# Reordering of the attention phase's start-up on ScalarE, VectorE and TensorE, with spare mixer semaphores removed

A Trainium2 kernel in raw Bass, reviewed for correctness before it was run.

## The reference

~~~python
import numpy as np
import jax
import jax.numpy as jnp
def _softmax(x, axis=-1):
    return jax.nn.softmax(x, axis=axis)
def _gelu(x):
    return jax.nn.gelu(x, approximate=True)
def _silu(x):
    return jax.nn.silu(x)
def _sigmoid(x):
    return jax.nn.sigmoid(x)
def _layernorm(x, axis=-1, eps=1e-05):
    m = jnp.mean(x, axis=axis, keepdims=True)
    v = jnp.var(x, axis=axis, keepdims=True)
    return (x - m) / jnp.sqrt(v + eps)
def _scatter_add(tgt, idx, src, axis=0):
    return tgt.at[idx].add(src)
def _segment_sum(src, seg, n):
    return jax.ops.segment_sum(src, seg, n)
kernel_name = 'mk_decoder_postln_d1_seqx_r8_cbb2b7'
def setup_inputs(seed: int=0):
    np.random.seed(seed)
    _w = jnp.asarray
    def _rec_inputs():
        import jax
        import jax.numpy as jnp
        _rk = jax.random.key(seed)
        x = 7.22e-05 + 1 * jax.random.normal(jax.random.fold_in(_rk, 1), (32, 128, 128), jnp.float32)
        _lenS = 128 - jax.random.randint(jax.random.fold_in(_rk, 7), (32,), 0, max(1, 128 // 4) + 1, jnp.int32)
        _lenS2 = 128 - jax.random.randint(jax.random.fold_in(_rk, 8), (32,), 0, max(1, 128 // 4) + 1, jnp.int32)
        _ctx_1024P = jax.random.normal(jax.random.fold_in(_rk, 11), (32, 16, 128), jnp.float32)
        _ctx_1024c = jax.random.dirichlet(jax.random.fold_in(_rk, 511), 0.3 * jnp.ones((16,), jnp.float32), (32, 128))
        _ctx_1024t = jnp.einsum('bsk,bkd->bsd', _ctx_1024c, _ctx_1024P)
        _ctx_1024t = _ctx_1024t * jax.lax.rsqrt(jnp.mean(jnp.square(_ctx_1024t)) + 1e-12) * 0.953939
        ctx_1024 = 4.13588e-05 + 0.999923 * (_ctx_1024t + 0.3 * jax.random.normal(jax.random.fold_in(_rk, 611), (32, 128, 128), jnp.float32))
        _validS = jnp.arange(128)[None, :] < _lenS[:, None]
        _validS2 = jnp.arange(128)[None, :] < _lenS2[:, None]
        _causal = jnp.tril(jnp.ones((128, 128), dtype=bool))
        mask_Bx1xSxS2_bk1 = jnp.broadcast_to(_validS2[:, None, None, :], (32, 1, 128, 128))
        return (x, ctx_1024, mask_Bx1xSxS2_bk1)
    x, ctx_1024, mask_Bx1xSxS2_bk1 = _rec_inputs()
    def _L0_attn_setup():
        import jax, jax.numpy as jnp
        import numpy as np
        import math
        D_MODEL = 128
        D_STATE = 128
        EXPAND = 2
        HEADDIM = 64
        NGROUPS = 1
        ROPE_FRACTION = 0.5
        A_FLOOR = 0.0001
        D_INNER = EXPAND * D_MODEL
        NHEADS = D_INNER // HEADDIM
        SPLIT = int(D_STATE * ROPE_FRACTION)
        R = SPLIT // 2
        D_IN_PROJ = 2 * D_INNER + 2 * D_STATE * NGROUPS + 3 * NHEADS + R
        BATCH = 1
        SEQLEN = 128
        def _mamba3_forward(u, w_in, w_out, dt_bias, D):
            b, l, _ = u.shape
            proj = u @ w_in.T
            sizes = [D_INNER, D_INNER, D_STATE * NGROUPS, D_STATE * NGROUPS, NHEADS, NHEADS, NHEADS, R]
            idx = np.cumsum(sizes)[:-1]
            z, x, B, C, dd_dt, dd_A, trap, angles = jnp.split(proj, idx, axis=-1)
            A = jnp.minimum(-jax.nn.softplus(dd_A), -A_FLOOR)
            dt = jax.nn.softplus(dd_dt + dt_bias)
            tr = jax.nn.sigmoid(trap)
            theta = jnp.cumsum(jnp.tanh(angles)[:, :, None, :] * dt[..., None] * jnp.pi, axis=1)
            x_h = x.reshape(b, l, NHEADS, HEADDIM)
            z_h = z.reshape(b, l, NHEADS, HEADDIM)
            B_h = B.reshape(b, l, NGROUPS, D_STATE)[:, :, 0, :]
            C_h = C.reshape(b, l, NGROUPS, D_STATE)[:, :, 0, :]
            def step(carry, inp):
                sr, si, px = carry
                dt_t, A_t, tr_t, th, bt, ct, xt = inp
                alpha = jnp.exp(A_t * dt_t)[:, :, None, None]
                beta = ((1.0 - tr_t) * dt_t)[:, :, None, None] * alpha
                gamma = (tr_t * dt_t)[:, :, None, None]
                base = bt[:, None, None, :] * (px[..., None] * beta + xt[..., None] * gamma)
                rc = jnp.cos(th)[:, :, None, :]
                rs = jnp.sin(th)[:, :, None, :]
                sr = sr * alpha + jnp.concatenate([base[..., :R] * rc, base[..., R:]], axis=-1)
                si = si * alpha + base[..., :R] * rs
                ctb = ct[:, None, None, :]
                y = jnp.sum((sr[..., :R] * rc + si * rs) * ctb[..., :R], axis=-1) + jnp.sum(sr[..., R:] * ctb[..., R:], axis=-1)
                return ((sr, si, xt), y)
            sr0 = jnp.zeros((b, NHEADS, HEADDIM, D_STATE), u.dtype)
            si0 = jnp.zeros((b, NHEADS, HEADDIM, R), u.dtype)
            px0 = jnp.zeros((b, NHEADS, HEADDIM), u.dtype)
            xs = (jnp.moveaxis(dt, 1, 0), jnp.moveaxis(A, 1, 0), jnp.moveaxis(tr, 1, 0), jnp.moveaxis(theta, 1, 0), jnp.moveaxis(B_h, 1, 0), jnp.moveaxis(C_h, 1, 0), jnp.moveaxis(x_h, 1, 0))
            _, ys = jax.lax.scan(step, (sr0, si0, px0), xs)
            y = jnp.moveaxis(ys, 0, 1) + D[None, None, :, None] * x_h
            out = y * jax.nn.silu(z_h)
            return out.reshape(b, l, D_INNER) @ w_out.T
        key = jax.random.key(seed)
        k0, k1, k2, k3 = jax.random.split(key, 4)
        u = jax.random.normal(k0, (BATCH, SEQLEN, D_MODEL), jnp.float32)
        w_in = jax.random.normal(k1, (D_IN_PROJ, D_MODEL), jnp.float32) * D_MODEL ** (-0.5)
        w_out = jax.random.normal(k2, (D_MODEL, D_INNER), jnp.float32) * D_INNER ** (-0.5)
        dt = jnp.exp(jax.random.uniform(k3, (NHEADS,), jnp.float32) * (math.log(0.1) - math.log(0.001)) + math.log(0.001))
        dt = jnp.maximum(dt, 0.0001)
        dt_bias = dt + jnp.log(-jnp.expm1(-dt))
        D = jnp.ones((NHEADS,), jnp.float32)
        return {'u': u, 'w_in': w_in, 'w_out': w_out, 'dt_bias': dt_bias, 'D': D}
    _L0_attn_all = _L0_attn_setup()
    _L0_attn_in = {k: v for k, v in _L0_attn_all.items() if k in ('w_in', 'w_out', 'dt_bias', 'D')}
    del _L0_attn_all
    def _L0_xattn_setup():
        import jax, jax.numpy as jnp
        import numpy as np
        B, S, D, H = (4, 256, 128, 16)
        HD = D // H
        key = jax.random.key(seed)
        ks = jax.random.split(key, 12)
        scale = 1.0 / np.sqrt(D)
        inp = {'queries': jax.random.normal(ks[0], (B, S, D), jnp.float32), 'keys': jax.random.normal(ks[1], (B, S, D), jnp.float32), 'values': jax.random.normal(ks[2], (B, S, D), jnp.float32), 'mask': jax.random.randint(ks[3], (B, 1, S, S), 0, 2).astype(bool), 'Wq': jax.random.normal(ks[4], (D, D), jnp.float32) * scale, 'bq': jnp.zeros((D,), jnp.float32), 'Wk': jax.random.normal(ks[5], (D, D), jnp.float32) * scale, 'bk': jnp.zeros((D,), jnp.float32), 'Wv': jax.random.normal(ks[6], (D, D), jnp.float32) * scale, 'bv': jnp.zeros((D,), jnp.float32), 'Wo': jax.random.normal(ks[7], (D, D), jnp.float32) * scale, 'bo': jnp.zeros((D,), jnp.float32)}
        return inp
    _L0_xattn_all = _L0_xattn_setup()
    _L0_xattn_in = {k: v for k, v in _L0_xattn_all.items() if k in ('Wq', 'bq', 'Wk', 'bk', 'Wv', 'bv', 'Wo', 'bo')}
    del _L0_xattn_all
    def _L0_ffn_setup():
        import jax, jax.numpy as jnp
        import numpy as np
        E = 16
        K = 4
        NG = 4
        TG = 2
        SCALE = 2.5
        NORM_TOPK = True
        H = 128
        I = 64
        SH_I = I * 2
        B, S = (2, 256)
        key = jax.random.key(seed)
        ks = jax.random.split(key, 9)
        def w(k, shape, fan_in):
            return jax.random.normal(k, shape, jnp.float32) * (1.0 / np.sqrt(fan_in))
        return {'hidden_states': jax.random.normal(ks[0], (B, S, H), jnp.float32), 'gate_w': w(ks[1], (E, H), H), 'gate_bias': jnp.zeros((E,), jnp.float32), 'Wg': w(ks[2], (E, I, H), H), 'Wu': w(ks[3], (E, I, H), H), 'Wd': w(ks[4], (E, H, I), I), 'Ws_g': w(ks[5], (SH_I, H), H), 'Ws_u': w(ks[6], (SH_I, H), H), 'Ws_d': w(ks[7], (H, SH_I), SH_I)}
    _L0_ffn_all = _L0_ffn_setup()
    _L0_ffn_in = {k: v for k, v in _L0_ffn_all.items() if k in ('gate_w', 'gate_bias', 'Wg', 'Wu', 'Wd', 'Ws_g', 'Ws_u', 'Ws_d')}
    del _L0_ffn_all
    return {'x': x, 'ctx_1024': ctx_1024, 'mask_Bx1xSxS2_bk1': mask_Bx1xSxS2_bk1, 'L0_attn_w_in': _L0_attn_in['w_in'], 'L0_attn_w_out': _L0_attn_in['w_out'], 'L0_attn_dt_bias': _L0_attn_in['dt_bias'], 'L0_attn_D': _L0_attn_in['D'], 'L0_xattn_Wq': _L0_xattn_in['Wq'], 'L0_xattn_bq': _L0_xattn_in['bq'], 'L0_xattn_Wk': _L0_xattn_in['Wk'], 'L0_xattn_bk': _L0_xattn_in['bk'], 'L0_xattn_Wv': _L0_xattn_in['Wv'], 'L0_xattn_bv': _L0_xattn_in['bv'], 'L0_xattn_Wo': _L0_xattn_in['Wo'], 'L0_xattn_bo': _L0_xattn_in['bo'], 'L0_ffn_gate_w': _L0_ffn_in['gate_w'], 'L0_ffn_gate_bias': _L0_ffn_in['gate_bias'], 'L0_ffn_Wg': _L0_ffn_in['Wg'], 'L0_ffn_Wu': _L0_ffn_in['Wu'], 'L0_ffn_Wd': _L0_ffn_in['Wd'], 'L0_ffn_Ws_g': _L0_ffn_in['Ws_g'], 'L0_ffn_Ws_u': _L0_ffn_in['Ws_u'], 'L0_ffn_Ws_d': _L0_ffn_in['Ws_d']}
def reference(x, ctx_1024, mask_Bx1xSxS2_bk1, L0_attn_w_in, L0_attn_w_out, L0_attn_dt_bias, L0_attn_D, L0_xattn_Wq, L0_xattn_bq, L0_xattn_Wk, L0_xattn_bk, L0_xattn_Wv, L0_xattn_bv, L0_xattn_Wo, L0_xattn_bo, L0_ffn_gate_w, L0_ffn_gate_bias, L0_ffn_Wg, L0_ffn_Wu, L0_ffn_Wd, L0_ffn_Ws_g, L0_ffn_Ws_u, L0_ffn_Ws_d):
    import jax
    import jax.numpy as jnp
    def _L0_attn_ref(u, w_in, w_out, dt_bias, D):
        import jax, jax.numpy as jnp
        import numpy as np
        import math
        D_MODEL = 128
        D_STATE = 128
        EXPAND = 2
        HEADDIM = 64
        NGROUPS = 1
        ROPE_FRACTION = 0.5
        A_FLOOR = 0.0001
        D_INNER = EXPAND * D_MODEL
        NHEADS = D_INNER // HEADDIM
        SPLIT = int(D_STATE * ROPE_FRACTION)
        R = SPLIT // 2
        D_IN_PROJ = 2 * D_INNER + 2 * D_STATE * NGROUPS + 3 * NHEADS + R
        BATCH = 1
        SEQLEN = 128
        def _mamba3_forward(u, w_in, w_out, dt_bias, D):
            b, l, _ = u.shape
            proj = u @ w_in.T
            sizes = [D_INNER, D_INNER, D_STATE * NGROUPS, D_STATE * NGROUPS, NHEADS, NHEADS, NHEADS, R]
            idx = np.cumsum(sizes)[:-1]
            z, x, B, C, dd_dt, dd_A, trap, angles = jnp.split(proj, idx, axis=-1)
            A = jnp.minimum(-jax.nn.softplus(dd_A), -A_FLOOR)
            dt = jax.nn.softplus(dd_dt + dt_bias)
            tr = jax.nn.sigmoid(trap)
            theta = jnp.cumsum(jnp.tanh(angles)[:, :, None, :] * dt[..., None] * jnp.pi, axis=1)
            x_h = x.reshape(b, l, NHEADS, HEADDIM)
            z_h = z.reshape(b, l, NHEADS, HEADDIM)
            B_h = B.reshape(b, l, NGROUPS, D_STATE)[:, :, 0, :]
            C_h = C.reshape(b, l, NGROUPS, D_STATE)[:, :, 0, :]
            def step(carry, inp):
                sr, si, px = carry
                dt_t, A_t, tr_t, th, bt, ct, xt = inp
                alpha = jnp.exp(A_t * dt_t)[:, :, None, None]
                beta = ((1.0 - tr_t) * dt_t)[:, :, None, None] * alpha
                gamma = (tr_t * dt_t)[:, :, None, None]
                base = bt[:, None, None, :] * (px[..., None] * beta + xt[..., None] * gamma)
                rc = jnp.cos(th)[:, :, None, :]
                rs = jnp.sin(th)[:, :, None, :]
                sr = sr * alpha + jnp.concatenate([base[..., :R] * rc, base[..., R:]], axis=-1)
                si = si * alpha + base[..., :R] * rs
                ctb = ct[:, None, None, :]
                y = jnp.sum((sr[..., :R] * rc + si * rs) * ctb[..., :R], axis=-1) + jnp.sum(sr[..., R:] * ctb[..., R:], axis=-1)
                return ((sr, si, xt), y)
            sr0 = jnp.zeros((b, NHEADS, HEADDIM, D_STATE), u.dtype)
            si0 = jnp.zeros((b, NHEADS, HEADDIM, R), u.dtype)
            px0 = jnp.zeros((b, NHEADS, HEADDIM), u.dtype)
            xs = (jnp.moveaxis(dt, 1, 0), jnp.moveaxis(A, 1, 0), jnp.moveaxis(tr, 1, 0), jnp.moveaxis(theta, 1, 0), jnp.moveaxis(B_h, 1, 0), jnp.moveaxis(C_h, 1, 0), jnp.moveaxis(x_h, 1, 0))
            _, ys = jax.lax.scan(step, (sr0, si0, px0), xs)
            y = jnp.moveaxis(ys, 0, 1) + D[None, None, :, None] * x_h
            out = y * jax.nn.silu(z_h)
            return out.reshape(b, l, D_INNER) @ w_out.T
        return _mamba3_forward(u, w_in, w_out, dt_bias, D)
    def _L0_xattn_ref(queries, keys, values, mask, Wq, bq, Wk, bk, Wv, bv, Wo, bo):
        import jax, jax.numpy as jnp
        import numpy as np
        B, S, D, H = (4, 256, 128, 16)
        HD = D // H
        b, sq, d = queries.shape
        def split_heads(x):
            return x.reshape(b, x.shape[1], H, HD).transpose(0, 2, 1, 3)
        q = split_heads(queries @ Wq + bq)
        k = split_heads(keys @ Wk + bk)
        v = split_heads(values @ Wv + bv)
        scores = jnp.einsum('bhqd,bhkd->bhqk', q, k) / jnp.sqrt(jnp.float32(HD))
        scores = jnp.where(mask, jnp.float32(-1000000000000000.0), scores)
        attn = jax.nn.softmax(scores, axis=-1)
        ctx = jnp.einsum('bhqk,bhkd->bhqd', attn, v)
        ctx = ctx.transpose(0, 2, 1, 3).reshape(b, sq, d)
        return ctx @ Wo + bo
    def _L0_ffn_ref(hidden_states, gate_w, gate_bias, Wg, Wu, Wd, Ws_g, Ws_u, Ws_d):
        import jax, jax.numpy as jnp
        import numpy as np
        E = 16
        K = 4
        NG = 4
        TG = 2
        SCALE = 2.5
        NORM_TOPK = True
        H = 128
        I = 64
        SH_I = I * 2
        B, S = (2, 256)
        x = hidden_states
        b, s, h = x.shape
        n = b * s
        xf = x.reshape(n, h)
        logits = xf @ gate_w.T
        scores = jax.nn.sigmoid(logits)
        sfc = scores + gate_bias
        epg = E // NG
        grp = sfc.reshape(n, NG, epg)
        g_scores = jax.lax.top_k(grp, 2)[0].sum(-1)
        _, gidx = jax.lax.top_k(g_scores, TG)
        gmask = jax.nn.one_hot(gidx, NG, dtype=sfc.dtype).sum(1)
        emask = jnp.repeat(gmask, epg, axis=1)
        masked = jnp.where(emask > 0, sfc, -jnp.inf)
        _, topk_idx = jax.lax.top_k(masked, K)
        topk_w = jnp.take_along_axis(scores, topk_idx, axis=1)
        if K > 1 and NORM_TOPK:
            topk_w = topk_w / (topk_w.sum(-1, keepdims=True) + 1e-20)
        topk_w = topk_w * SCALE
        cw = (jax.nn.one_hot(topk_idx, E, dtype=topk_w.dtype) * topk_w[..., None]).sum(1)
        hg = jnp.einsum('nh,eih->nei', xf, Wg)
        hu = jnp.einsum('nh,eih->nei', xf, Wu)
        act = jax.nn.silu(hg) * hu
        y = jnp.einsum('nei,ne,ehi->nh', act, cw, Wd)
        shared = jax.nn.silu(xf @ Ws_g.T) * (xf @ Ws_u.T) @ Ws_d.T
        y = y + shared
        return (x + y.reshape(b, s, h)).astype(hidden_states.dtype)
    x = _layernorm(x + _L0_attn_ref(x, L0_attn_w_in, L0_attn_w_out, L0_attn_dt_bias, L0_attn_D), axis=-1)
    x = _layernorm(x + _L0_xattn_ref(x, ctx_1024, ctx_1024, mask_Bx1xSxS2_bk1, L0_xattn_Wq, L0_xattn_bq, L0_xattn_Wk, L0_xattn_bk, L0_xattn_Wv, L0_xattn_bv, L0_xattn_Wo, L0_xattn_bo), axis=-1)
    x = _layernorm(x + _L0_ffn_ref(x, L0_ffn_gate_w, L0_ffn_gate_bias, L0_ffn_Wg, L0_ffn_Wu, L0_ffn_Wd, L0_ffn_Ws_g, L0_ffn_Ws_u, L0_ffn_Ws_d), axis=-1)
    return x
_drawn_inputs = setup_inputs
def setup_inputs(seed=0):
    import zlib
    import numpy as np
    out = dict(_drawn_inputs(seed))
    spreads = {'L0_attn_D': (1.0, 0.2),
     'L0_xattn_bq': (0.0, 0.1),
     'L0_xattn_bk': (0.0, 0.1),
     'L0_xattn_bv': (0.0, 0.1),
     'L0_xattn_bo': (0.0, 0.1),
     'L0_ffn_gate_bias': (0.0, 0.1)}
    factors = {}
    for name, (base, spread) in spreads.items():
        noise = np.random.default_rng([zlib.crc32(name.encode()), seed]).standard_normal(out[name].shape)
        drawn = base * np.exp(spread * noise) if base else spread * noise
        out[name] = jnp.asarray(drawn.astype(out[name].dtype))
    for name, factor in factors.items():
        out[name] = (out[name] * factor).astype(out[name].dtype)
    return out
~~~

## The kernel before

This version passed the check below.

Parts that the change does not touch are left out, as marked.

~~~python
from contextlib import ExitStack
import concourse.bass as bass
from concourse import mybir
F32 = mybir.dt.float32
F32R = mybir.dt.float32r
BF16 = mybir.dt.bfloat16
U8 = mybir.dt.uint8
ALU = mybir.AluOpType
ACT = mybir.ActivationFunctionType
AX_X = mybir.AxisListType.X
P = 128
NSEQ = 32
GS = 4
NG = NSEQ // GS
GT = GS * P
D_INNER = 256
HEADS = 4
HD = D_INNER // HEADS
ROT = 32
PLAIN = P - ROT
SMALL = 3 * HEADS + ROT
O_Z, O_X, O_B, O_C, O_S = 0, 256, 512, 640, 768
A_FLOOR = 1e-4
LN_EPS = 1e-5
ROUND = 12582912.0
TWO_PI = 6.283185
NEG = -30000.0
XH = 16
XD = P // XH
SENTINEL, TAKEN = -3.0e38, 3.0e38
PREPARED = 6
TWO_ONES = 1 + 0x3F80 / 2**23
MASKED = -1.0e15
KINDS = 4
EXPERTS = 16
EI = 64
CHUNKS = EXPERTS * EI // P
NC = CHUNKS + 1
SCALE = 2.5
class Sem:
    def __init__(self, ctx, nc, name, n=1, by=1):
        self.sem = ctx.enter_context(nc.semaphore(name))
# ... lines 43 to 47 left out
class DmaSem:
    def __init__(self, ctx, nc, name, dmas=1):
        self.sem = [ctx.enter_context(nc.semaphore(f"{name}{k}")) for k in range(2)]
# ... lines 51 to 56 left out
def pairs(eng, group):
    with eng.Fori(0, NG // 2 - 1) as i:
        group(2 * i, 0, 2)
        group(2 * i + 1, 1, 2)
    group(NG - 2, 0, 1)
    group(NG - 1, 1, 0)
def ahead(eng, group):
    with eng.Fori(0, NG // 2 - 2) as i:
        group(2 * i, 0, 4)
        group(2 * i + 1, 1, 4)
    for left in range(3, -1, -1):
        group(NG - 1 - left, (NG - 1 - left) % 2, left)
def bc(ap, shape):
    return ap.to_broadcast(shape)
def residual_dve(dve, g, bank, other, normed, done, passed, res, stats, mv, times=1.0):
    residual_sum(dve, g, bank, other, normed, done, res, times)
    statistics(dve, g, done, passed, res, stats, mv)
def residual_sum(dve, g, bank, other, normed, done, res, times=1.0):
    dve.wait_ge(normed.sem, normed.at(g - 1, 3))
    dve.scalar_tensor_tensor(res[:, :, :], other, times, bank[:, :].rearrange("p (b d) -> p b d", b=GS), ALU.mult, ALU.add)\
        .then_inc(done.sem, 1)
def statistics(dve, g, done, passed, res, stats, mv):
    dve.wait_ge(done.sem, done.at(g, 0))
    for b in range(GS):
        dve.bn_stats(stats[:, b, :], res[:, b, :]).then_inc(done.sem, 1)
    dve.wait_ge(done.sem, done.at(g, GS))
    dve.sem_inc(passed, 1)
    for b in range(GS):
        dve.bn_aggr(mv[:, b, :], stats[:, b, :]).then_inc(done.sem, 1)
def normalise_pool(pool, g, res_ready, done, res, mv, rstd, norm_c, out, out_free=None):
    pool.wait_ge(res_ready.sem, res_ready.at(g, 2 * GS))
    pool.tensor_tensor(rstd[:, :], mv[:, :, 1], norm_c[:, 0, :], ALU.add).then_inc(done.sem, 1)
    pool.tensor_tensor(res[:, :, :], res[:, :, :], bc(mv[:, :, 0:1], [P, GS, P]), ALU.subtract).then_inc(done.sem, 1)
    pool.wait_ge(done.sem, done.at(g, 1))
    pool.tensor_tensor(rstd[:, :], rstd[:, :], norm_c[:, 1, :], ALU.pow).then_inc(done.sem, 1)
    if out_free:
        pool.wait_ge(*out_free)
    pool.wait_ge(done.sem, done.at(g, 2))
    pool.tensor_tensor(out, res[:, :, :], bc(rstd[:, :, None], [P, GS, P]), ALU.mult).then_inc(done.sem, 1)
AT = ((0, 1, 2), (0, 2, 1))
NP, KEPT = 6, 4
AGAIN = (1, 2)
class Projections:
    pass
def projection_tensors(ctx, nc, t):
    def sb(name, shape, dt=F32):
        return ctx.enter_context(nc.sbuf_tensor(name, shape, dt))
# ... lines 104 to 114 left out
    a.dram = [nc.dram_tensor(n, (2, 2, KEPT, P, 2 * P), BF16, kind="Internal").ap() for n in ("q_scratch", "k_scratch")]
    a.first = sb("q_stack0", [P, 2, XH // 2, 2 * P], BF16), sb("k_stack0", [P, 2, XH // 2, 2 * P], BF16)
    a.ones = ctx.enter_context(nc.semaphore("k_stack0_ones"))
# ... lines 118 to 123 left out
    a.stored = DmaSem(ctx, nc, "q_stored", 3), DmaSem(ctx, nc, "k_stored", 3)
    a.stacked = [[DmaSem(ctx, nc, f"{x}_stacked{h}_", n) for h in range(2)] for x, n in (("q", 4), ("k", 4))]
    return a
def context_hi(act, a, g, par):
# ... lines 128 to 170 left out
def store_parts(sp, a, g, par, which):
    sp.wait_ge(a.third[which].sem, a.third[which].at(g))
    for done in a.stacked[which]:
        sp.wait_ge(done.sem[par], done.at(g - 2, par))
    part, rows, done = a.part[which], a.dram[which][par], a.stored[which].sem[par]
# ... lines 176 to 180 left out
def stack(sp, a, par, half, which, tile):
    rows = a.dram[which][par, half].rearrange("r (e j c) t -> j r e (c t)", e=XD, j=2)
    again = AGAIN[which]
    for j in range(2):
        for r, src in ((0, rows[j]), (KEPT, rows[j][again:again + NP - KEPT])):
            n = (KEPT, NP - KEPT)[r == KEPT]
            sp.dma_start(tile[64 * j + r * XD:64 * j + (r + n) * XD, half, :, :].rearrange("p c t -> p (c t)"),
                         src.rearrange("r e x -> (r e) x")).then_inc(a.stacked[which][half].sem[par], 16)
def mixer_output(pe, t, g, bank):
    pe.wait_ge(t["y_gated"].sem, t["y_gated"].at(g, 1))
    pe.wait_ge(t["x1_res"].sem, t["x1_res"].at(g - 1, 0))
    for b in range(GS):
        for k in range(2):
# ... lines 194 to 196 left out
def mixer(nc, t, d, psum, a):
    with ExitStack() as ctx:
        def sb(name, shape, dt=F32):
            return ctx.enter_context(nc.sbuf_tensor(name, shape, dt))
        def sem(name, n=1, by=1):
            return Sem(ctx, nc, name, n, by)
        ident, ident32, norm_c = t["ident"], t["ident32"], t["norm_c"]
        xT = t["x2"]
        w_feat = sb("w_feat", [P, 2, 4, P], F32R)
        w_z = sb("w_z", [P, 2, D_INNER], F32R)
        w_x = sb("w_x", [P, 2, D_INNER], F32R)
        w_dx = sb("w_dx", [P, 2, D_INNER], F32R)
        w_out = t["w_out"]
        upto = sb("upto", [P, P])
        phase, sine_table = sb("phase", [P, 1]), sb("sine_table", [P, 1])
        soft = sb("soft", [P, NSEQ, 2 * HEADS])
        gate = sb("gate", [P, NSEQ, HEADS])
        ngate = sb("ngate", [P, NSEQ, HEADS])
        shares = sb("shares", [P, 2, NSEQ, HEADS])
        gamma, beta = shares[:, 0], sb("beta", [P, NSEQ, HEADS])
        decay = sb("decay", [P, NSEQ, HEADS])
        alpha = sb("alpha", [P, NSEQ, HEADS])
        upto_s = sb("neg_sums", [P, NSEQ, HEADS])
        sum_rows = sb("sum_rows", [P, P])
        half_dt = sb("half_dt", [P, NSEQ, HEADS])
        th = sb("th", [P, NSEQ, ROT])
        w_loaded, const = sem("w_loaded", 1, 16), sem("const")
        wprep = sem("wprep")
        expo = sb("expo", [P, 2, HEADS, P])
        xhl = sb("xhl", [P, 2, 2, GS, P], F32R)
        prev = sb("prev", [P, 2, D_INNER])
        turns = sb("turns", [P, GS, HEADS, 2, ROT])
        ang, frac = sb("ang", [P, 2, GT]), sb("frac", [P, 2, GT])
        trig = sb("trig", [P, 2, GT])
        whole = trig
        s_hi, s_lo = sem("x_hi"), sem("x_lo")
        s_coef, s_share, s_alpha = (ctx.enter_context(nc.semaphore(n)) for n in ("exponents_pool", "shares_pool", "alpha_ready"))
        s_turns, s_theta, s_ang = sem("turns_ready", 2), sem("theta_mm", 2), sem("ang_ready", 2)
        s_whole, s_frac, s_trig = sem("whole_ready", 2), sem("frac_ready", 2), sem("trig_ready", 2)
        s_feat = sem("feat_mm", 6)
        s_hiz = sem("feat_act", 4)
        s_prod = sem("feat_dve", 8)
        s_row = [sem(f"row_loaded{b}", 1, 16) for b in range(GS)]
        s_sel = sem("row_causal", GS)
        s_sums, s_summed = (ctx.enter_context(nc.semaphore(n)) for n in ("sums_mm", "sums_copied"))
        s_stored = ctx.enter_context(nc.semaphore("rows_stored"))
        pool_passed = ctx.enter_context(nc.semaphore("mixer_pool_passed"))
        rows_dram = nc.dram_tensor("sum_rows_scratch", (NSEQ * HEADS, P), F32, kind="Internal").ap()
        rows = sb("rows", [P, GS, HEADS, P])
# ... lines 246 to 250 left out
        sp_passed = ctx.enter_context(nc.semaphore("mixer_sp_passed"))
        s_later = ctx.enter_context(nc.semaphore("later_shares"))
# ... lines 253 to 256 left out
        act_passed = ctx.enter_context(nc.semaphore("mixer_act_passed"))
        dve_passed = ctx.enter_context(nc.semaphore("mixer_dve_passed"))
        P0, P1, PX0, PX1, GA, GB, PY0, PY1 = psum
        pair = t["pair"]
        HALVES = (slice(0, NSEQ // 2), slice(NSEQ // 2, NSEQ))
# ... lines 262 to 362 left out
        with ExitStack() as c1:
            w_in = c1.enter_context(nc.sbuf_tensor("w_in", [P, O_S + SMALL], F32))
            w_dx32 = c1.enter_context(nc.sbuf_tensor("w_dx32", [P, D_INNER], F32))
            dt_bias = c1.enter_context(nc.sbuf_tensor("dt_bias", [P, 2 * HEADS], F32))
            d_skip = c1.enter_context(nc.sbuf_tensor("d_skip", [P, HEADS], F32))
            scratch = c1.enter_context(nc.sbuf_tensor("scratch", [P, P], F32))
            small = c1.enter_context(nc.sbuf_tensor("small", [P, NSEQ, SMALL], F32))
            e8 = c1.enter_context(nc.sbuf_tensor("e8", [P, NSEQ, 2 * HEADS], F32))
            s8 = c1.enter_context(nc.sbuf_tensor("s8", [P, NSEQ, 2 * HEADS], F32))
            q8 = c1.enter_context(nc.sbuf_tensor("q8", [P, NSEQ, 2 * HEADS], F32))
            p8 = c1.enter_context(nc.sbuf_tensor("p8", [P, NSEQ, 2 * HEADS], F32))
            wqk = c1.enter_context(nc.sbuf_tensor("wqk", [P, 2, P], F32))
            s_att = c1.enter_context(nc.semaphore("att_weights"))
            BIASED, DONE = (18, 36), (35, 53)
            s_xt = [c1.enter_context(nc.semaphore(f"xt_loaded{g}")) for g in range(NG)]
            s_mm = c1.enter_context(nc.semaphore("small_mm"))
            s_ev = c1.enter_context(nc.semaphore("small_copied"))
            s_act = c1.enter_context(nc.semaphore("small_act"))
            s_dve = c1.enter_context(nc.semaphore("small_dve"))
            s_pool = c1.enter_context(nc.semaphore("mixer_consts"))
            s_wl = c1.enter_context(nc.semaphore("mixer_weights"))
            s_win = c1.enter_context(nc.semaphore("w_in_loaded"))
            block = c1.enter_context(nc.Block())
            @block.sync
            def _(sp):
                sp.dma_start(w_in[:, :], d["w_inT"]).then_inc(s_win, 16)
                for g in range(NG):
                    sp.dma_start(xT[:, g * GS:(g + 1) * GS, :], d["xT"][:, g * GT:(g + 1) * GT]
                                 .rearrange("p (b t) -> p b t", t=P)).then_inc(s_xt[g], 16)
# ... lines 392 to 434 left out
            def _(pe):
                for s in (s_theta, s_feat, s_xx, s_g, s_y, s_o):
                    s.prime(pe)
                pe.wait_ge(s_win, 16)
                for g in range(NG):
                    pe.wait_ge(s_xt[g], 16)
                    if g >= 2:
# ... lines 442 to 445 left out
                    mm.then_inc(s_mm, 1)
                pe.wait_ge(s_ev, NG)
                pe.wait_ge(s_pool, 2)
                sums(pe, 0, PX0)
# ... lines 450 to 453 left out
            def _(act):
# ... lines 455 to 458 left out
                for half, seqs in enumerate(HALVES):
                    for g in range(half * NG // 2, (half + 1) * NG // 2):
                        act.wait_ge(s_mm, g + 1)
                        act.activation(small[:, g * GS:(g + 1) * GS, :], psum[g % 2][:, 0:GS * SMALL], ACT.Copy).then_inc(s_ev, 1)
                    act.wait_ge(s_ev, (half + 1) * NG // 2)
                    act.activation(th[:, seqs, :], small[:, seqs, 12:SMALL], ACT.Tanh).then_inc(s_act, 1)
                    act.activation(ngate[:, seqs, :], small[:, seqs, 8:12], ACT.Exp, scale=-1.0).then_inc(s_act, 1)
# ... lines 466 to 475 left out
            def _(dve):
# ... lines 477 to 510 left out
                for half, seqs in enumerate(HALVES):
                    u, e, s, q, p = (x[:, seqs, :] for x in (soft, e8, s8, q8, p8))
                    dve.wait_ge(s_ev, (half + 1) * NG // 2)
                    link(dve.tensor_tensor(u, small[:, seqs, 0:8], bc(dt_bias[:, None, :], [P, NSEQ // 2, 8]), ALU.add))
                    assert steps[0] == BIASED[half], steps
# ... lines 516 to 769 left out
        def _(pe):
# ... lines 771 to 782 left out
            def scores(g, par, b):
# ... lines 784 to 789 left out
                for k in range(2):
                    for j, bank in enumerate((GA, GB)):
# ... lines 792 to 794 left out
                        if k:
                            mm.then_inc(s_g.sem, 1)
            def first_scores(g, par):
                pe.wait_ge(s_prod.sem, s_prod.at(g, 5))
                scores(g, par, 0)
# ... lines 800 to 813 left out
            def group(g, par, left):
# ... lines 815 to 822 left out
                for b in range(1, GS):
# ... lines 824 to 831 left out
                    if not left and b == 2:
                        pe.wait_ge(a.dve[1].sem, a.dve[1].at(0))
                        project(pe, a, 1, 1, P1)
                if not left:
                    pe.wait_ge(a.dve[0].sem, a.dve[0].at(0))
                    transpose_x1(pe, a, t, x1[:, GS:2 * GS, :], P0)
# ... lines 838 to 842 left out
                if left:
                    first_scores(g + 1, 1 - par)
                    mixer_output(pe, t, g, PX1)
                else:
# ... lines 847 to 851 left out
            tokens(0, 0, 0)
            first_scores(0, 0)
            pairs(pe, group)
def attention(nc, t, d, psum, a, e):
    NROW = NP * XD
    UNITS = 4
    DIAG = P + XD
    with ExitStack() as ctx:
        def sb(name, shape, dt=F32):
            return ctx.enter_context(nc.sbuf_tensor(name, shape, dt))
        def sem(name, n=1, by=1):
            return Sem(ctx, nc, name, n, by)
        def raw(name):
            return ctx.enter_context(nc.semaphore(name))
# ... lines 866 to 881 left out
        xb = sb("xb", [P, GS, P])
        res, stats, mv, rstd = t["res"], t["stats"], t["mv"], t["rstd"]
        x1, x2, ident, ident32, norm_c = (t[k] for k in ("x1", "x2", "ident", "ident32", "norm_c"))
        d_mask = a.d_mask
        d_c, (d_q, d_k) = a.d_c, a.stacked
        d_m = [DmaSem(ctx, nc, f"max_stacked{h}_", 2) for h in range(2)]
        d_ms = [DmaSem(ctx, nc, f"max_stored{h}_") for h in range(2)]
        m_dram = nc.dram_tensor("max_scratch", (2, 2, 48, 2 * P), BF16, kind="Internal").ap()
        g_mask = sem("mask_ready", GS)
        a_exp, a_mt = sem("prob_ready", 4 * GS), sem("nmT_ready", 2)
        p_x, v_x, (v_q, v_k) = a.p_x, a.v_x, a.dve
        v_v, v_norm, v_max = sem("v_ready", GS), sem("ctx_norm", 2), sem("max_ready", 4 * GS)
# ... lines 894 to 900 left out
        g_init = raw("att_pool_init")
        sp_passed, act_passed, dve_passed, pe_passed = raw("att_sp_passed"), raw("att_act_passed"), raw("att_dve_passed"), raw("att_pe_passed")
        pool_passed = raw("att_pool_passed")
        TT0, TT1, SS0, SS1, U0, U1, PF, PO = psum
        block = ctx.enter_context(nc.Block())
        ORDER = (0, 2, 1, 3)
# ... lines 907 to 909 left out
        def _(sp):
# ... lines 911 to 937 left out
            stacks(1, 1, 1)
            sp.wait_ge(x1_out.sem, x1_out.at(NG - 1, 3))
            ahead(sp, group)
        @block.gpsimd
        def _(pool):
# ... lines 943 to 971 left out
            def group(g, par, left):
                if left == 2:
                    load_weights(pool, d, e)
                if left:
# ... lines 976 to 981 left out
                    if left >= 2:
                        pool.wait_ge(v_split.sem, v_split.at(g + 2, 7))
                    normalise_pool(pool, g, v_res, g_out, res, mv, rstd, norm_c, x2[:, bass.ds(g * GS, GS), :])
                    biased(g + 1)
            masks(0, 0, (0, 1, 2, 3))
# ... lines 987 to 1000 left out
            context_lo(2, 0)
            normalise_pool(pool, NG - 1, t["x1_res"], x1_out, res, mv, rstd, norm_c, x1[:, NSEQ - GS:, :])
            pool.wait_ge(x1_out.sem, x1_out.at(NG - 1, 3))
            biased(0)
            pool.wait_ge(g_mask.sem, g_mask.at(1, GS - 1))
# ... lines 1006 to 1009 left out
        def _(act):
            for s in (a_exp, a_mt, a_ctx, *d_m, *d_ms, e.a_x, e.a_l, e.a_c, e.a_f, e.d_stored):
                s.prime(act)
            def exps(g, b, p):
# ... lines 1014 to 1018 left out
            def store_max(g, par, half):
                act.wait_ge(p_mt.sem, p_mt.at(g, half))
                act.wait_ge(d_ms[half].sem[1 - par], d_ms[half].at(g - 1, 1 - par))
                tok = slice(half * 2 * P, half * 2 * P + 2 * P)
                act.activation(nmT[:, tok], PO[:, :].bitcast(BF16)[0:48, tok], ACT.Copy).then_inc(a_mt.sem, 1)
                act.wait_ge(a_mt.sem, a_mt.at(g, half))
                act.sem_inc(act_passed, 1)
                act.wait_ge(d_m[half].sem[par], d_m[half].at(g - 2, par))
                act.dma_start(m_dram[par, half], nmT[:, tok]).then_inc(d_ms[half].sem[par], 16)
            def stack_max(g, par, half):
                act.wait_ge(d_ms[half].sem[par], d_ms[half].at(g, par))
                for j in range(2):
# ... lines 1031 to 1038 left out
            def group(g, par, left):
# ... lines 1040 to 1043 left out
                exps(g, 0, 1)
                if not left:
                    act.wait_ge(e.steps, PREPARED)
                    x2T_hi(act, e, 0, 0)
                exps(g, 1, 0)
                if left >= 2:
                    part_second(act, a, g + 2, 1)
                stack_max(g, par, 1)
                exps(g, 1, 1)
                if left >= 2:
                    part_first(act, a, g + 2, par, 0, PF)
                if not left:
                    logit_tanh(act, e, 0)
                exps(g, 2, 0)
# ... lines 1058 to 1060 left out
                if left:
                    store_max(g + 1, 1 - par, 0)
                if left >= 3:
                    context_hi(act, a, g + 3, 1 - par)
                exps(g, 3, 0)
                if left:
                    stack_max(g + 1, 1 - par, 0)
                exps(g, 3, 1)
                if not left:
                    copy_weights(act, e, 0, 0)
                context(g)
                if left:
                    store_max(g + 1, 1 - par, 1)
            part_first(act, a, 1, 1, 0, TT1)
            part_second(act, a, 1, 0)
            act.wait_ge(d_mask.sem[1], d_mask.at(1, 1))
            act.wait_ge(g_mask.sem, g_mask.at(0, GS - 1))
            for b in range(GS):
                act.activation(mask[:, 1, b, :, :].rearrange("p k t -> p (k t)"),
                               mask8[:, 1, b * KINDS * P:(b + 1) * KINDS * P], ACT.Copy).then_inc(g_mask.sem, 1)
            store_max(0, 0, 0)
            context_hi(act, a, 2, 0)
            stack_max(0, 0, 0)
            store_max(0, 0, 1)
            ahead(act, group)
        @block.vector
        def _(dve):
            dve.memset(e.open_[:, :, EXPERTS:], SENTINEL)
            for s in (v_v, v_norm, v_max, v_split, v_res, e.v_x, e.v_sc, e.v_grp, e.v_sel):
                s.prime(dve)
            def values(g, par, bank=PF):
                dve.wait_ge(p_v.sem, p_v.at(g))
                dve.wait_ge(p_u.sem, p_u.at(g - 2, GS - 1))
                for b in range(GS):
                    dst = v_d[:, par, b, :].rearrange("p (i c) -> p i c", i=UNITS)[:, :, 0:P]\
                        .rearrange("p i (c e) -> p i c e", e=4 * XD)[:, :, :, 0:XD]
                    dve.tensor_tensor(dst, bank[:, b * P:(b + 1) * P].rearrange("p (c i e) -> p i c e", c=4, i=4),
                                      b_v[:, :].rearrange("p (c i e) -> p i c e", c=4, i=4), ALU.add).then_inc(v_v.sem, 1)
            def maxima(g, b, ns=range(UNITS)):
                for n in ns:
                    u = ORDER[n]
                    dve.wait_ge(p_s.sem, p_s.at(g, 4 * b + n))
                    dve.wait_ge(v_split.sem, v_split.at(g - 1, 7))
                    dve.tensor_reduce(nmax[:, b, 4 * u:4 * u + 4], (SS0, SS1)[n % 2][:, :].rearrange("p (i k) -> p i k", i=4),
# ... lines 1105 to 1121 left out
                dve.wait_ge(v_split.sem, v_split.at(g, 4 * half + 1))
                dve.scalar_tensor_tensor(part(1), of(nrest), 1.0, of(nrest), ALU.mult, ALU.max).then_inc(v_split.sem, 1)
                dve.wait_ge(v_split.sem, v_split.at(g, 4 * half + 2))
                dve.scalar_tensor_tensor(part(2), of(nrest), 1.0, part(1), ALU.mult, ALU.subtract).then_inc(v_split.sem, 1)
            def invert(g):
                dve.wait_ge(p_c.sem, p_c.at(g))
                dve.reciprocal(recip[:, :], U1[:, 0:P]).then_inc(v_norm.sem, 1)
            def norm(g):
                dve.wait_ge(p_b.sem, p_b.at(g))
                dve.wait_ge(a_ctx.sem, a_ctx.at(g))
                flat = ctxT[:, :, :].rearrange("p b t -> p (b t)")
                dve.tensor_tensor(flat, flat, U1[:, :], ALU.mult).then_inc(v_norm.sem, 1)
            def head(g, par, left, before=None):
                if left:
                    maxima(g + 1, 0, (0, 1))
                if before:
                    norm(g - 1)
                if left >= 2:
                    part_rest(dve, a, g + 2, 1, PF)
                if left:
                    maxima(g + 1, 0, (2, 3))
                if left >= 2:
                    x1T_lo(dve, a, g + 2, PO)
                if left:
                    maxima(g + 1, 1, (0, 1))
                if before:
                    dve.wait_ge(p_o.sem, p_o.at(g - 1))
                    dve.wait_ge(g_x.sem, g_x.at(g - 1))
                    residual_sum(dve, g - 1, U1, xb[:, :, :], g_out, v_res, res)
                if left:
                    maxima(g + 1, 1, (2, 3))
                    split_maxima(g + 1, 0)
                if left >= 2:
                    part_rest(dve, a, g + 2, 0, PF)
                if left:
                    maxima(g + 1, 2)
                if before:
                    statistics(dve, g - 1, v_res, dve_passed, res, stats, mv)
            def group(g, par, left):
                if not left:
                    dve.wait_ge(e.steps, PREPARED)
                    x2T_lo(dve, e, 0, 0)
                if not left:
                    expert_scores(dve, e, 0)
                    group_sums(dve, e, 0)
# ... lines 1167 to 1172 left out
                invert(g)
                if left >= 2:
                    values(g + 2, par)
                if left:
                    head(g + 1, 1 - par, left - 1, True)
                else:
                    norm(g)
                    dve.wait_ge(p_o.sem, p_o.at(g))
                    dve.wait_ge(g_x.sem, g_x.at(g))
                    residual_dve(dve, g, U1, xb[:, :, :], g_out, v_res, dve_passed, res, stats, mv)
            part_rest(dve, a, 1, 0, TT1)
            first_maxima(0)
            first_maxima(1)
            split_maxima(0, 0)
            first_maxima(2)
            first_maxima(3)
            split_maxima(0, 1)
            dve.wait_ge(g_init, 2)
            values(0, 0, U0)
            dve.wait_ge(g_init, 10)
            values(1, 1, PF)
            statistics(dve, NG - 1, t["x1_res"], dve_passed, res, stats, mv)
            head(0, 0, 4)
            dve.wait_ge(x1_out.sem, x1_out.at(NG - 1, 3))
            ahead(dve, group)
        @block.tensor
        def _(pe):
            for s in (p_s, p_t, p_u, p_c, p_mt, p_o, p_b, e.p_x, e.p_l, e.p_c, e.p_u):
                s.prime(pe)
            def x1T(g):
                pe.wait_ge(x1_out.sem, x1_out.at(g, 3))
                pe.wait_ge(a_mt.sem, a_mt.at(g - 2, 1))
                transpose_x1(pe, a, t, x1[:, g * GS:(g + 1) * GS, :], PO)
            def k_proj(g):
                pe.wait_ge(v_v.sem, v_v.at(g - 1, GS - 1))
                project(pe, a, g, 1, PF)
            def q_proj(g):
                pe.wait_ge(v_k.sem, v_k.at(g, 0))
                project(pe, a, g, 0, PF)
            def values(g, par):
                pe.wait_ge(v_q.sem, v_q.at(g, 0))
                project_v(pe, t, a, par, PF)
            def stacked(g, par, half):
                pe.wait_ge(d_k[half].sem[par], d_k[half].at(g, par))
                pe.wait_ge(d_q[half].sem[par], d_q[half].at(g, par))
# ... lines 1218 to 1242 left out
            def both(g, par, b, left, p):
# ... lines 1244 to 1246 left out
                if left:
                    if b % 2 == 0 and p == 0:
                        stacked(g + 1, 1 - par, b // 2)
                    scores(g + 1, 1 - par, b, p)
            def weigh(g, par, b, k):
# ... lines 1252 to 1273 left out
            def spread_sums(g):
# ... lines 1275 to 1277 left out
                mm.then_inc(p_b.sem, 1)
            def max_rows(g, half, freed):
                pe.wait_ge(v_split.sem, v_split.at(g, 4 * half + 3))
                pe.wait_ge(*freed)
# ... lines 1282 to 1295 left out
            def group(g, par, left):
                if not left:
                    pe.wait_ge(e.steps, PREPARED)
                    pe.wait_ge(g_out.sem, g_out.at(0, 3))
# ... lines 1300 to 1304 left out
                if left >= 2:
                    q_proj(g + 2)
                if not left:
                    expert_logits(pe, e, 0)
                weigh(g, par, 0, 1)
# ... lines 1310 to 1312 left out
                if left:
                    max_rows(g + 1, 0, (v_x.sem, v_x.at(g + 2)) if left >= 2 else (a_mt.sem, a_mt.at(g, 1)))
                weigh(g, par, 1, 1)
                both(g, par, 3, left, 0)
                weigh(g, par, 2, 0)
                both(g, par, 3, left, 1)
                weigh(g, par, 2, 1)
                if not left:
                    transpose_weights(pe, e, 0)
                if left >= 2:
                    values(g + 2, par)
                weigh(g, par, 3, 1)
                weigh(g, par, 3, 0)
                if left:
                    max_rows(g + 1, 1, (a_mt.sem, a_mt.at(g + 1, 0)))
                    both(g + 1, 1 - par, 0, left - 1, 0)
                spread_sums(g)
                if left:
                    head_parts(g + 1, 1 - par, left - 1)
                    both(g + 1, 1 - par, 0, left - 1, 1)
                output(g)
            def first_scores(b, p):
                banks = ((SS0, SS1), (TT0, TT1))[p]
                if b == 0 and p == 1:
                    pe.wait_ge(v_q.sem, v_q.at(1, 0))
                pe.wait_ge(v_max.sem, v_max.at(0, 4 * b + 2 * p - 3))
                masked(banks, 0, b, 2)
                products(banks, q_stack, k_stack, NROW, 0, b, p, p_s)
            stacked(0, 0, 0)
            for b in range(2):
                for p in range(2):
                    first_scores(b, p)
            project_v(pe, t, a, 1, PF)
            max_rows(0, 0, (t["x1_res"].sem, t["x1_res"].at(NG - 1, 0)))
            stacked(0, 0, 1)
            for b in range(2, GS):
                for p in range(2):
                    first_scores(b, p)
            max_rows(0, 1, (a_mt.sem, a_mt.at(0, 0)))
            pe.wait_ge(g_init, 9)
            both(0, 0, 0, 4, 0)
            head_parts(0, 0, 4)
            both(0, 0, 0, 4, 1)
            for g in range(NG):
                group(g, g % 2, NG - 1 - g)
class ExpertState:
    pass
def expert_tensors(ctx, nc, t, psum, a):
    def sb(name, shape, dt=F32):
        return ctx.enter_context(nc.sbuf_tensor(name, shape, dt))
    def sem(name, n=1):
        return Sem(ctx, nc, name, n)
    e = ExpertState()
    e.PF, e.ident32 = psum[6], t["ident32"]
    e.w_raw = sb("w_raw", [P, 2, NC, P])
    e.cw_rows = sb("cw_rows", [EXPERTS, GT])
    e.cw_dram = nc.dram_tensor("cw_scratch", (2, EXPERTS, GT), F32, kind="Internal").ap()
    e.w_up = sb("w_up", [P, 2, 2, NC, P], F32R)
    e.w_down = sb("w_down", [P, NC, P])
    e.wg_raw = sb("wg_raw", [P, EXPERTS])
    e.xT32 = a.rest[:, 0, :]
    e.bias = sb("bias", [P, EXPERTS])
    e.before = sb("before", [P, 4, 4])
    e.xT_hl = [sb("xT_hl_c0", [P, 2, GT], F32R)]
    e.th16 = sb("th16", [P, GS, EXPERTS])
# ... lines 1378 to 1387 left out
    e.loaded, e.steps, e.dve_passed = (ctx.enter_context(nc.semaphore(n)) for n in
# ... lines 1389 to 1394 left out
def prepare_pool(pool, e):
    before, steps = e.before, e.steps
    pool.memset(before[:, :, :], 1.0).then_inc(steps, 1)
    pool.wait_ge(steps, 1)
    pool.affine_select(out=before[:, :, :], in_=before[:, :, :], compare_op=ALU.is_gt, fill=0.0, base=0,
                       pattern=[[1, 4], [-1, 4]], channel_multiplier=0).then_inc(steps, 1)
def load_weights(pool, d, e):
# ... lines 1402 to 1457 left out
def rank_groups(dve, e, g):
# ... lines 1459 to 1463 left out
    step(5, dve.tensor_tensor(e.lead[:, :, :, :], other, mine, ALU.subtract))
    step(6, dve.scalar_tensor_tensor(e.tie[:, :, :, :], e.lead[:, :, :, :], 0.0, bc(e.before[:, None, :, :], [P, GS, 4, 4]),
                                     ALU.is_ge, ALU.mult))
    step(7, dve.scalar_tensor_tensor(e.tie[:, :, :, :], e.lead[:, :, :, :], 0.0, e.tie[:, :, :, :], ALU.is_gt, ALU.max))
# ... lines 1468 to 1470 left out
def select_experts(dve, e, g):
# ... lines 1472 to 1475 left out
    step(0, dve.tensor_tensor(e.open_[:, :, 0:EXPERTS].rearrange("p b (q e) -> p b q e", q=4),
                              e.biased[:, :, :].rearrange("p b (q e) -> p b q e", q=4),
                              bc(e.penalty[:, :, :, None], [P, GS, 4, 4]), ALU.add))
    dve.sem_inc(e.dve_passed, 1)
    for b in range(GS):
        dve.max(e.top[:, b, :], e.open_[:, b, 0:EXPERTS]).then_inc(e.v_sel.sem, 1)
    dve.wait_ge(e.v_sel.sem, e.v_sel.at(g, 4))
    step(5, dve.memset(e.top[:, :, 4:], SENTINEL))
    dve.sem_inc(e.dve_passed, 1)
    for b in range(GS):
        dve.match_replace(e.marked[:, b, :], e.top[:, b, :], e.open_[:, b, :], TAKEN).then_inc(e.v_sel.sem, 1)
# ... lines 1487 to 1513 left out
def experts(nc, t, d, out, psum, e):
    with ExitStack() as ctx:
        def sb(name, shape, dt=F32):
            return ctx.enter_context(nc.sbuf_tensor(name, shape, dt))
        def sem(name, n=1, by=1):
            return Sem(ctx, nc, name, n, by)
        def raw(name):
            return ctx.enter_context(nc.semaphore(name))
# ... lines 1522 to 1527 left out
        share = sb("share", [P, CHUNKS, GT])
        res, stats, mv, rstd = t["res"], t["stats"], t["mv"], t["rstd"]
        normed = sb("normed", [P, 2, GS, P])
        x2, ident32, norm_c = t["x2"], t["ident32"], t["norm_c"]
# ... lines 1532 to 1536 left out
        v_res, g_out, x2_out = sem("res_c_ready", 1 + 2 * GS), sem("out_ready", 4), t["x2_out"]
        dve_passed = e.dve_passed
        GG, UU, PF, PO = psum[0:3], psum[3:6], psum[6], psum[7]
        block = ctx.enter_context(nc.Block())
        @block.sync
        def _(sp):
# ... lines 1543 to 1567 left out
            load_shares(0, 0)
            sp.wait_ge(x2_out.sem, x2_out.at(NG - 1, 3))
            pairs(sp, group)
            for g in (NG - 2, NG - 1):
                sp.wait_ge(d_out.sem[g % 2], d_out.at(g, g % 2))
        @block.gpsimd
        def _(pool):
            g_out.prime(pool)
            def group(g, par, left):
                if left == 2:
                    x2T_lo(pool, e, g + 2, par)
                normalise_pool(pool, g, v_res, g_out, res, mv, rstd, norm_c, normed[:, par, :, :],
                               (d_out.sem[par], d_out.at(g - 2, par)))
            normalise_pool(pool, NG - 1, t["x2_res"], x2_out, res, mv, rstd, norm_c, x2[:, NSEQ - GS:, :])
            x2T_lo(pool, e, 1, 1)
            pairs(pool, group)
# ... lines 1584 to 1610 left out
        def _(dve):
# ... lines 1612 to 1645 left out
            hidden(0, 0, 1)
            dve.wait_ge(x2_out.sem, x2_out.at(NG - 1, 3))
            for g in range(NG):
                group(g, g % 2, min(2, NG - 1 - g))
# ... lines 1650 to 1696 left out
def build(nc, d, out):
    with ExitStack() as ctx:
        t = {}
        low = [ctx.enter_context(nc.psum_tensor(f"bank{k}", [P, 512], F32)) for k in range(4)]
        t["pair"] = ctx.enter_context(nc.psum_tensor("bank_pair", [P, 2, 512], F32))
        psum = [*low, *(t["pair"][:, j, :] for j in range(2)),
                *(ctx.enter_context(nc.psum_tensor(f"bank{k}", [P, 512], F32)) for k in range(6, 8))]
        for k in ("x1", "x2"):
            t[k] = ctx.enter_context(nc.sbuf_tensor(k, [P, NSEQ, P], F32))
        t["ident"] = ctx.enter_context(nc.sbuf_tensor("ident", [P, P], BF16))
        t["ident32"] = ctx.enter_context(nc.sbuf_tensor("ident32", [P, P], F32))
        for name in ("w_v", "w_o", "b_v", "b_o"):
            t[name] = ctx.enter_context(nc.sbuf_tensor(name, [P, P], F32))
        a = projection_tensors(ctx, nc, t)
        t["w_out"] = ctx.enter_context(nc.sbuf_tensor("w_out", [P, 2, P], F32))
        t["y"] = ctx.enter_context(nc.sbuf_tensor("y", [P, 2, GT], F32))
        t["xres1"] = ctx.enter_context(nc.sbuf_tensor("xres1", [P, GS, P], F32))
        t["y_gated"], t["out_mm"], t["x_in"] = Sem(ctx, nc, "y_gated", 2), Sem(ctx, nc, "out_mm"), DmaSem(ctx, nc, "x_in")
        for name, shape in (("res", [P, GS, P]), ("stats", [P, GS, 6]), ("mv", [P, GS, 2]), ("rstd", [P, GS])):
            t[name] = ctx.enter_context(nc.sbuf_tensor(name, shape, F32))
        for x in ("x1", "x2"):
            t[x + "_res"], t[x + "_out"] = Sem(ctx, nc, x + "_sum_ready", 1 + 2 * GS), Sem(ctx, nc, x + "_ready", 4)
        t["norm_c"] = ctx.enter_context(nc.sbuf_tensor("norm_c", [P, 2, GS], F32))
# ... lines 1720 to 1723 left out
_DRAM = {
# ... lines 1725 to 1747 left out
def kernel(**inputs):
# ... lines 1749 to 1752 left out
    d = {k: nc.dram_tensor(k + "_in", a.shape, mybir.dt.from_np(a.dtype), kind="ExternalInput").ap() for k, a in arrays.items()}
    out = nc.dram_tensor("out", (NSEQ * P, P), F32, kind="ExternalOutput").ap()
# ... lines 1755 to 1758 left out
~~~

## The change

The change shortens the prologue of the attention phase. TensorE starts the scores of sequence 2 before it transposes the first half of the row maxima. It also starts group 0's first transposed scores before it transposes the second half. ScalarE issues the stacking of the first maxima before its context work, and VectorE moves the last mixer group's layer-norm statistics into `head`, behind the first maxima of group 1. Three semaphores of the mixer that are no longer needed are dropped.

~~~diff
--- before.py
+++ after.py
@@ -219,10 +219,8 @@
         upto_s = sb("neg_sums", [P, NSEQ, HEADS])
         sum_rows = sb("sum_rows", [P, P])
         half_dt = sb("half_dt", [P, NSEQ, HEADS])
         th = sb("th", [P, NSEQ, ROT])
-        w_loaded, const = sem("w_loaded", 1, 16), sem("const")
-        wprep = sem("wprep")
         expo = sb("expo", [P, 2, HEADS, P])
         xhl = sb("xhl", [P, 2, 2, GS, P], F32R)
         prev = sb("prev", [P, 2, D_INNER])
         turns = sb("turns", [P, GS, HEADS, 2, ROT])
@@ -1078,10 +1076,10 @@
             for b in range(GS):
                 act.activation(mask[:, 1, b, :, :].rearrange("p k t -> p (k t)"),
                                mask8[:, 1, b * KINDS * P:(b + 1) * KINDS * P], ACT.Copy).then_inc(g_mask.sem, 1)
             store_max(0, 0, 0)
+            stack_max(0, 0, 0)
             context_hi(act, a, 2, 0)
-            stack_max(0, 0, 0)
             store_max(0, 0, 1)
             ahead(act, group)
         @block.vector
         def _(dve):
@@ -1139,8 +1137,10 @@
                 if left >= 2:
                     part_rest(dve, a, g + 2, 1, PF)
                 if left:
                     maxima(g + 1, 0, (2, 3))
+                if not before:
+                    statistics(dve, NG - 1, t["x1_res"], dve_passed, res, stats, mv)
                 if left >= 2:
                     x1T_lo(dve, a, g + 2, PO)
                 if left:
                     maxima(g + 1, 1, (0, 1))
@@ -1190,9 +1190,8 @@
             dve.wait_ge(g_init, 2)
             values(0, 0, U0)
             dve.wait_ge(g_init, 10)
             values(1, 1, PF)
-            statistics(dve, NG - 1, t["x1_res"], dve_passed, res, stats, mv)
             head(0, 0, 4)
             dve.wait_ge(x1_out.sem, x1_out.at(NG - 1, 3))
             ahead(dve, group)
         @block.tensor
@@ -1342,16 +1341,16 @@
             for b in range(2):
                 for p in range(2):
                     first_scores(b, p)
             project_v(pe, t, a, 1, PF)
+            stacked(0, 0, 1)
+            first_scores(2, 0)
             max_rows(0, 0, (t["x1_res"].sem, t["x1_res"].at(NG - 1, 0)))
-            stacked(0, 0, 1)
-            for b in range(2, GS):
-                for p in range(2):
-                    first_scores(b, p)
-            max_rows(0, 1, (a_mt.sem, a_mt.at(0, 0)))
+            for b, p in ((2, 1), (3, 0), (3, 1)):
+                first_scores(b, p)
             pe.wait_ge(g_init, 9)
             both(0, 0, 0, 4, 0)
+            max_rows(0, 1, (a_mt.sem, a_mt.at(0, 0)))
             head_parts(0, 0, 4)
             both(0, 0, 0, 4, 1)
             for g in range(NG):
                 group(g, g % 2, NG - 1 - g)
~~~

## The check

The check is the build for the chip, then a run in the instruction-level simulator with its race detector on. The run must end, and the outputs must be finite and agree with the reference within bounds. The ways it can end:

A. it passes
B. a data race: two accesses to the same memory (SBUF, PSUM or DRAM) that nothing orders, a PSUM bank conflict among them
C. a semaphore race: a wait that different increments can meet, or an increment or clear that is not ordered with a wait and can change what the wait sees
D. deadlock or hang: instructions wait on each other for ever, whether the build finds the cycle, the simulator stops, or the run times out
E. NaN or inf turns up in an output or on the way
F. wrong values: finite, but they differ from the reference by more than the check allows
G. a read of memory that was never written or still holds another tile's data, or an access out of bounds
H. the build refuses the kernel: no space, an operand or instruction that the hardware rules do not allow, or a check of the builder such as low-precision accumulation
I. the chip stops the program with an error

## The review, before the run

**Removed semaphores.** `w_loaded`, `const` and `wprep` appear in no shown line. The mixer's shown waits use `s_pool`, `s_win` and others. A hidden use would stop the build with a name error, which is unlikely.

**ScalarE order.** `stack_max(0, 0, 0)` now precedes `context_hi(act, a, 2, 0)`. It needs only the store DMA that `store_max(0, 0, 0)` issued. `context_lo(2, 0)` on GpSimd and the later key projection of group 2 wait a little longer, but nothing in `stack_max` waits for them. This is safe.

**Statistics on VectorE.** `before` is falsy only in `head(0, 0, 4)`, so `statistics` still runs exactly once and its increments of `x1_res` are unchanged.
- It now follows `maxima(1, 0, (0, 1))`, `part_rest(2, 1)` and `maxima(1, 0, (2, 3))`.
- Those need PE's `both(0, 0, 0, 4, ·)` and `head_parts`, ScalarE's first exponentials, and GpSimd's `context_lo(2, 0)`, which stands before `normalise_pool`.
- SP's `stacks(1, 1, 1)` stands before its wait on `x1_out.at(NG - 1, 3)`. No cycle shows.
- VectorE next writes `res`, `stats` and `mv` after its own wait on `x1_out.at(NG - 1, 3)`, which stays before `ahead`.

**`first_scores(2, 0)` ahead of `max_rows(0, 0)`.** Its wait is `v_max.at(0, 5)`. That covers maxima 4 and 5, the last readers of SS0 and SS1. `stacked(0, 0, 1)` moved with it. `max_rows(0, 0)` needs `v_split.at(0, 3)`, which VectorE reaches before `first_maxima(2)`. There is no deadlock.

**`max_rows(0, 1)` behind `both(0, 0, 0, 4, 0)`.**
- PO is safe. `max_rows(0, 1)` keeps its wait on `a_mt.at(0, 0)`, and `x1T(2)` waits for `a_mt.at(0, 1)`.
- ScalarE's `store_max(0, 0, 1)` waits longer, but `both` needs only `stack_max(0, 0, 0)`, which is already issued.
- `nmax` may now be rewritten for group 1 before `max_rows(0, 1)` runs. `maxima` waits for `v_split.at(0, 7)`, and the transposes should read the split parts.

**TT0 and TT1: the place that deserves the least trust.** In the prologue these banks serve the direct scores: `banks = ((SS0, SS1), (TT0, TT1))[p]`.
- The last use is `first_scores(3, 1)`. Its wait, `v_max.at(0, 11)`, frees the previous contents of TT0 and TT1. It then fills both banks for maxima 14 and 15, which VectorE reads in `first_maxima(3)`.
- PE's next writer of those banks is the transposed half of `both(0, 0, 0, 4, 0)`. Its body is partly hidden. In the steady state only ScalarE's exponentials read TT, so the natural guard there is `a_exp`, and for group 0, sequence 0 that is met by `prime`.
- The maxima wait d_m of half 0 leads back to `v_split.at(0, 3)`. VectorE reaches that before `first_maxima(2)`, so it says nothing about maxima 14 and 15.
- `pe.wait_ge(g_init, 9)` appears to count GpSimd's initial fills, not VectorE's reads.
- `scores(1, 1, 0, 0)` should wait for all 16 maxima, but it comes after the transposed products inside `both`.

In the old order, `max_rows(0, 1)` waited for `v_split.at(0, 7)` before `both`. VectorE produces that value only after `first_maxima(3)`, so the wait also freed TT0 and TT1. The move takes that edge away, and no shown line replaces it. PE may write TT0 or TT1 while VectorE still reduces it.

The Trainium skill's "PSUM — Partial Sum Buffer" page says the hardware does not arbitrate such an overlap in one bank and quadrant, so a semaphore must order it. The DMA round trip of the maxima probably hides the overlap in time, but it is not an ordering. Only a guard inside the hidden lines of `both` or its helper would close this.

**Numerics, shapes, uninitialised reads.** No operand, dtype or shape changes. Every value is computed by the same instructions, so a failure other than an ordering one is unlikely.

Chances: A 31%, B 57%, C 2%, D 5%, E 1%, F 1%, G 1%, H 1%, I 1%.

Forecast: B.

## The result

The version failed with a data race.

~~~text
PsumBankConflict: PSUM bank conflict (core 0): PE WRITE(bank0) and the earlier DVE READ(bank0) both use PSUM bank 0, partitions 0-31, and nothing orders them: the earlier instruction is DVE instruction #304 and engine PE is only synchronized with DVE instructions through #301. Two engines may not access one 2048-byte PSUM bank within the same 32-partition quadrant at the same time, reads included and whether or not their bytes overlap (here partitions 0-127 on DVE and 0-127 on PE): the bank is one single-ported RAM per partition and the hardware does not arbitrate. On trn2 the NEFF runs to completion and NRT reports TRAINIUM_NC_ERROR_TYPE_PSUM_COLLISION (NRT_EXEC_COMPLETED_WITH_ERR, code 1004), a colliding read can return corrupted data and a colliding Activation or DVE write is mostly dropped; measured for every pairing of a PE write, an Activation read or write and a DVE read or write in one block, clean across quadrants and across banks. Order the two with a semaphore wait, or put them on different banks. (neuron-cc's scheduler fences such pairs, in a pass concourse does not run; Tile serializes the accesses to each PSUM bank.)
Prior Instruction I-4021 : DVE TensorReduce wait:S[score_mm]>=47 out=[dt.float32@nmax_set+52:[[64, 128], [1, 4]]] in=[dt.float32@bank0_set:[[512, 128], [128, 4], [1, 128]]] op=AluOpType.max axis=AxisListType.X negate=True  update:S[max_ready]++1
Current Instruction I-4937 :  PE Matmult wait:S[prob_ready]>=32 out=[dt.float32@bank0_set:[[512, 128], [128, 4], [1, 64]]] in=[dt.bfloat16@neg_i_set:[[128, 64], [0, 4], [1, 64]], dt.bfloat16@mask_set:[[4096, 64], [1, 128]]] start_tensor_calc=True stop_tensor_calc=False tile_size=(64, 128) tile_position=(0, 0) 
~~~

## The repair

A later version passed the same check. Against the failing version:

~~~diff
--- before.py
+++ after.py
@@ -1341,18 +1341,19 @@
             for b in range(2):
                 for p in range(2):
                     first_scores(b, p)
             project_v(pe, t, a, 1, PF)
             stacked(0, 0, 1)
             first_scores(2, 0)
             max_rows(0, 0, (t["x1_res"].sem, t["x1_res"].at(NG - 1, 0)))
             for b, p in ((2, 1), (3, 0), (3, 1)):
                 first_scores(b, p)
+            pe.wait_ge(v_max.sem, v_max.at(0, 4 * GS - 1))
             pe.wait_ge(g_init, 9)
             both(0, 0, 0, 4, 0)
             max_rows(0, 1, (a_mt.sem, a_mt.at(0, 0)))
             head_parts(0, 0, 4)
             both(0, 0, 0, 4, 1)
             for g in range(NG):
                 group(g, g % 2, NG - 1 - g)
 class ExpertState:
     pass
~~~

## Why

**The fault.** It is the move of `max_rows(0, 1, (a_mt.sem, a_mt.at(0, 0)))` from before `both(0, 0, 0, 4, 0)` to after it. That call contained the only shown wait that kept PE off TT0 and TT1 until VectorE had reduced their last scores.

**Which read.** `TT0, TT1, SS0, SS1, U0, U1, PF, PO = psum` makes TT0 bank 0. The reported TensorReduce writes `nmax_set+52`, with a row of 64 elements.
- `nmax[:, b, 4 * u:4 * u + 4]` with 16 columns per `b` gives 52 = 3·16 + 4, so `b` = 3 and `u` = 1.
- In `ORDER = (0, 2, 1, 3)` the value 1 stands at `n` = 2, so this is maximum 4·3 + 2 = 14 of group 0.
- The wait `S[score_mm]>=47` fits: two primed groups of 16, plus 15.
- The scores were put there by `first_scores(3, 1)`, whose `banks` are `(TT0, TT1)`.

**What PE had waited for.** `first_scores(3, 1)` waits for `v_max.at(0, 4 * b + 2 * p - 3)`, which is `at(0, 11)`. That frees the old contents of the banks and says nothing of the new ones. The tool reports PE synchronized with DVE through #301, while the reader is #304. If the maxima are consecutive on VectorE, #301 is maximum 11 and #304 is maximum 14, which matches.

**What the writer waited for.** The reported matmul carries `wait:S[prob_ready]>=32`. That semaphore is `a_exp`, with 4·GS = 16 steps per group, so 32 is two groups' worth. `s.prime(act)` supplies it before any exponential of group 0 runs. In the steady state this wait appears to protect TT from ScalarE's reads (the body of `exps` is left out). In the prologue the reader is VectorE, and the wait is already met.

**Why the earlier order passed.** `max_rows(0, 1)` waits for `v_split.at(g, 4 * half + 3)`, here `at(0, 7)`. VectorE runs `first_maxima(3)` before `split_maxima(0, 1)`, so the wait also covered maxima 14 and 15. The edge was a side effect of the call's position.

**The repair.** The single added line is `pe.wait_ge(v_max.sem, v_max.at(0, 4 * GS - 1))`, placed before `both(0, 0, 0, 4, 0)`. It waits for maximum 15, and VectorE works through the maxima in order, so it frees TT0 (14) and TT1 (15). This is a real cure: the writer now waits for completion of the very reads it was not ordered with. It adds no deadlock: the repaired version passes, and the old order already waited before `both` for the later `v_split.at(0, 7)`.

**What the repair keeps.** The repaired version keeps the removal of the three semaphores, the earlier `stack_max(0, 0, 0)`, the moved `statistics`, the earlier `stacked(0, 0, 1)` and `first_scores(2, 0)`, and `max_rows(0, 1)` behind `both`. It passes with all of them. The late transposition is therefore harmless in itself; only the lost edge mattered.

**Not settled.** Part of the body of `both`, and the bodies of `first_maxima` and the `Sem` methods, are left out. That the reported matmul belongs to `both(0, 0, 0, 4, 0)` is inferred from its wait and from where the repair stands. By the same reasoning TT1 was exposed too, with maximum 15, but the tool names bank 0 only.

## On a chip

Yes, if the two overlap in time: the Trainium skill's "PSUM — Partial Sum Buffer" page says a TensorE write and a VectorE read in one bank and quadrant are not arbitrated, end in status 1004 and mostly give the reader wrong data. Whether they would meet in time on a chip is not run; nothing in the code forbids it.

## The review in hindsight

The review named the fault and chose the right letter. The deciding step was to ask what the moved call had ordered besides its own operands: "In the old order, `max_rows(0, 1)` waited for `v_split.at(0, 7)` before `both`", and VectorE produces that value "only after `first_maxima(3)`".

It also tested several other waits as substitutes and found none that served. It said that `v_max.at(0, 11)` frees only the previous contents, that `a_exp` "is met by `prime`", and that `g_init` appears to count other work. The tool message bears out the first two: `prob_ready>=32` is the primed value, and PE is synchronized three DVE instructions short of the reader.

The 31% on a pass fits the doubt that the review named: a guard in the hidden lines of `both` or its helper.

## What to carry to other kernels

When a call is moved, list every wait inside it and ask which later accesses relied on that wait by position, not only which operands the call itself uses. Check in particular a prologue that lends a PSUM bank to a different reader than the steady state: the steady-state guard may name the wrong engine, and for the first trip it may already be met by priming. A wait that frees a bank before it is filled does not cover the reads of what is then put in it; the next writer needs a wait that covers those reads.
